# A change to a kernel

A Trainium2 kernel in raw Bass. Each change is traced through the code before it is run; then its result is given, and at the end why.

## The inputs

From the reference program:

~~~python
kernel_name = 'mk_decoder_preln_d1_seqx_r8_6e1b73'
~~~

The reference program's inputs, by name, type and shape:

~~~text
x: float32 [8, 128, 512]
ctx_4096: float32 [8, 128, 512]
itok_BxS2_0_2047: int32 [8, 128]
L0_attn_Wq_down: float32 [512, 64]
L0_attn_Wq_up: float32 [64, 512]
L0_attn_Wq_rope: float32 [512, 8192]
L0_attn_Wkv_down: float32 [512, 64]
L0_attn_Wk_up: float32 [64, 512]
L0_attn_Wv_up: float32 [64, 512]
L0_attn_Wk_rope: float32 [512, 64]
L0_attn_Wo: float32 [512, 512]
L0_xattn_Wq: float32 [512, 512]
L0_xattn_Wk: float32 [512, 128]
L0_xattn_Wv: float32 [512, 128]
L0_xattn_Wo: float32 [512, 512]
L0_ffn_gate_w: float32 [8, 512]
L0_ffn_base_w: float32 [512, 512]
L0_ffn_base_b: float32 [512]
L0_ffn_lora_A: float32 [8, 16, 512]
L0_ffn_lora_B: float32 [8, 512, 16]
~~~

## The kernel

This version passes the check below. Parts that the changes do not touch are left out, as marked.

~~~python
import math
from contextlib import ExitStack
import concourse.bass as bass
from concourse import mybir
F32 = mybir.dt.float32
F16 = mybir.dt.float16
I32 = mybir.dt.int32
ALU = mybir.AluOpType
ACT = mybir.ActivationFunctionType
AX = mybir.AxisListType
P = 128
B, S, DM = 8, 128, 512
TOK = B * S
KT = DM // P
HALF = TOK // 2
EPS = 1e-5
WS = 256.0
H, HD, RD, LAT = 128, 4, 64, 64
GH = 4
NG = H // GH
HT = H // KT
GW = GH * RD
CR = 3 * HD
CROW = RD
MROW = RD + GH * CR
MS = 16.0
ATT_SCALE = float(HD + RD) ** -0.5
VC = HD + 1
XH, NKV, XD_, THETA = 32, 8, 16, 10000.0
REP = XH // NKV
HF = XD_ // 2
XT_H = P // XD_
XS = float(XD_) ** -0.5
XVC = XD_ + 1
KW = NKV * XD_
XROW = P // 2
X3 = 3 * XD_
UQ, UC = XT_H // 2, XT_H // 2 + XT_H // REP
NU = B * KT
TWO_PI = (6.28125, 0.0019340515136718750, 1.2556659146e-06)
MAGIC = 1.5 * 2 ** 23
E, R, SCALING = 8, 16, 2.0
AG = E * R + E
def build(nc, x, ctxT, pos, wdkr, wup, wqr, wo, xwq, xwkv, xwo, bw, ag, lb, bb, out):
    es = ExitStack()
    with es:
        def sem(name):
            return es.enter_context(nc.semaphore(name))
        top = [(nc.sbuf_base + 63) // 64 * 64]
        size = {F32: 4, F16: 2, I32: 4}
        def sb(name, shape, dt=F32):
            n = size[dt]
            for s in shape[1:]:
                n *= s
            at = top[0]
            top[0] = at + (n + 63) // 64 * 64
            return nc.alloc_sbuf_tensor_at(name, shape, dt, offset=at)
        xs = sb("xs", [P, B, DM])
        ident = sb("ident", [P, P])
# ... lines 60 to 82 left out
        before = sb("before", [P, E, E])
# ... lines 84 to 89 left out
        QC = sb("QC", [P, 2, 2, GH, HALF], F16)
        t2_at = top[0]
        QS = sb("QS", [P, 2, 2, GH, HALF], F16)
        KC = sb("KC", [P, 2, TOK], F16)
        KS = sb("KS", [P, TOK], F16)
        pr_at = top[0]
        PR = sb("PR", [P, B, GH * S])
        v_at = top[0]
        V = sb("V", [P, B, H, VC])
        Vg = sb("Vg", [P, 2, B, 32])
        os_at = top[0]
        OS = sb("OS", [P, 2, GH * S])
# ... lines 102 to 118 left out
        CS = sb("CS", [P, 2, TOK], F16)
        assert top[0] <= os_at + 2 * GH * S * 4
        top[0] = end1 - 4 * KT * TOK * 2
        U = sb("U", [P, KT, TOK])
        SU = sb("SU", [P, KT, TOK])
# ... lines 124 to 135 left out
        bias = sb("bias", [P, DM])
# ... lines 137 to 145 left out
        kst = sb("kst", [P, 2, NKV, 2, XROW], F16)
# ... lines 147 to 149 left out
        Al = sb("Al", [P, 3, 2, KT, S], F16)
        rt = sb("rt", [P, 2, DM])
        qr = sb("qr", [P, DM])
        KQ = sb("KQ", [P, 2, UC, S], F16)
        xvz = sb("xvz", [P, B, NKV, 32])
        xm = sb("xm", [P, 4, REP])
        XP = sb("XP", [P, 4, REP, S])
        XPT = sb("XPT", [P, 4, REP, S])
        OW = sb("OW", [P, 2 * S])
        rz = sb("rz", [P, XT_H])
        O2 = sb("O2", [P, 2, DM])
# ... lines 161 to 170 left out
        PS = es.enter_context(nc.psum_tensor("PS", [P, 8, 512], F32))
        PT16 = PS[:, 0, :].bitcast(F16)
        YD = nc.dram_tensor("q_content_parts", [H, CR, TOK], F16, kind="Internal").ap()
        XD = nc.dram_tensor("k_content_parts", [H, CR, TOK], F16, kind="Internal").ap()
        OD = nc.dram_tensor("head_outputs", [NG, GH * VC, GH, B, S], F32, kind="Internal").ap()
# ... lines 176 to 200 left out
        s_kv, s_kvo, s_kvr, s_kx = sem("kv_ready"), sem("kv_out"), sem("k_roped"), sem("k_spread")
# ... lines 202 to 209 left out
        s_xvz, s_ow, s_bk = sem("xv_zeros"), sem("xo_copied"), sem("xo_turned")
        s_xqa, s_qst, s_kst = sem("xq_added"), sem("xq_high"), sem("xk_parts")
        s_xt, s_kq = sem("kq_turned"), sem("kq_out")
        s_s, s_xm, s_ex, s_pt = sem("xs_ready"), sem("xmax_ready"), sem("xexp_ready"), sem("pT_ready")
        s_pe = [sem("pT_out0"), sem("pT_out1")]
        s_xo, s_xon = sem("xo_ready"), sem("xo_out")
        s_ot, s_oT, s_oTl, s_o2, s_x2 = sem("oT_ready"), sem("oT_high"), sem("oT_low"), sem("o2_ready"), sem("x2_ready")
        s_xb, s_lg, s_ge = sem("bias_added"), sem("low_ready"), sem("low_out")
# ... lines 218 to 220 left out
        EARLY = 6
        FIRST, LAST = -2 * KT, (B + 3) * KT - 3
        bQ, bA, bB, bM, bO = (0, 1), (2, 3), (4, 5), 6, 7
        def base_bank(v):
            return bF[1] if v < B - 2 else 2 + v % 2
        bT = (0, 1, 6, 7)
        block = es.enter_context(nc.Block())
        def latents(CS, KS):
            return [(CS[:, w], 2 + t, RD * w, t) for w in range(2) for t in range(2)] + \
                [(KS, 4 + t, RD * t, t) for t in range(2)]
        def looped(eng, step, first, last):
            with eng.Fori(0, (last - first + 1) // 2) as i:
                step(2 * i + first, 1)
                step(2 * i + first + 1, 0)
        def spelled(step, first, last):
            for g in range(first, last + 1):
                step(g, g % 2)
        def reached(g, first, behind=0):
            return not isinstance(g, int) or first <= g < NG + behind
        @block.sync
        def _(sp):
# ... lines 242 to 255 left out
            def store(T):
                sp.wait_ge(s_uh, 4 * (T + 1))
                sp.wait_ge(s_ul, 4 * (T + 1))
                for p, (q, k) in enumerate([(0, 2), (0, 3), (1, 2)]):
                    for D, w in ((YD, q), (XD, k)):
                        sp.dma_start(D[HT * T:HT * (T + 1), HD * p:HD * (p + 1), :],
                                     stg[:, w, T, :]).then_inc(s_yx[T > 0], 16)
            def contents(g, par):
                if not isinstance(g, int) or g >= 2:
                    sp.wait_ge(s_b, 8 * (g - 1))
                for j in range(GH):
                    r = CROW + CR * j
                    sp.dma_start(QC[r:r + CR, par, :, j, :], YD[bass.ds(g * GH + j, 1)].rearrange("h r k -> (h r) k")
                                 ).then_inc(s_y[par], 16)
                sp.dma_start(KC[CROW:MROW, par, :], XD[bass.ds(g * GH, GH)].rearrange("h r k -> (h r) k")
                             ).then_inc(s_y[par], 16)
            def q_again(g, par, t):
                sp.wait_ge(s_qh, 8 * g + 4 * (t + 1))
                sp.dma_start(QS[RD:P, par, t], QC[0:RD, par, t]).then_inc(s_qd[t], 16)
            def maxima(g, par, t):
                sp.wait_ge(s_me, 2 * g + t + 1)
                sp.dma_start(QC[MROW:MROW + 1, par, t], mT[:, t, :]).then_inc(s_md[t], 16)
            def outputs(g, t):
                sp.wait_ge(s_oe, 2 * g + t + 1)
                for b in range(4):
                    sp.dma_start(OD[bass.ds(g, 1), :, :, 4 * t + b, :].rearrange("a r j q -> (a r) j q"),
                                 OS[32 * b:32 * b + GH * VC, t, :]).then_inc(s_od[t], 16)
# ... lines 283 to 302 left out
            def gather(T, j):
                for t in range(2):
                    sp.wait_ge(s_od[t], 64 * (T + 1) * NG // KT)
                src = OD[T * NG // KT:(T + 1) * NG // KT].rearrange("g r j b q -> g r j (b q)")
                rows = slice(j * P // GH, (j + 1) * P // GH)
                sums = src[:, VC * j + HD:VC * (j + 1), j, :].to_broadcast([NG // KT, HD, TOK])
                sp.dma_start(U[rows, T, :], src[:, VC * j:VC * j + HD, j, :]).then_inc(s_ud[T], 16)
                sp.dma_start(SU[rows, T, :], sums).then_inc(s_ud[T], 16)
# ... lines 311 to 331 left out
            sp.wait_ge(s_q, 4 * NG)
            sp.dma_start(lb_sb[:], lb).then_inc(s_ffn, 16)
            sp.dma_start(bias[:], bb.to_broadcast([P, DM])).then_inc(s_ffn, 16)
            for b in range(B):
                sp.wait_ge(s_x3, b + 1)
                sp.dma_start(out[b], xs[:, b, :]).then_inc(s_out, 16)
            sp.wait_ge(s_out, 16 * B)
        @block.gpsimd
        def _(pool):
            nc.gpsimd.memset(ident[:], 0.0).then_inc(s_pch, 1)
            pool.wait_ge(s_pch, 1)
            nc.gpsimd.affine_select(out=ident[:], in_=ident[:], compare_op=ALU.not_equal, fill=1.0,
                                    base=0, pattern=[[-1, P]], channel_multiplier=1).then_inc(s_id, 1)
# ... lines 345 to 349 left out
            nc.gpsimd.memset(before[:], 1.0).then_inc(s_con, 1)
            pool.wait_ge(s_con, 1)
            nc.gpsimd.affine_select(out=before[:], in_=before[:], compare_op=ALU.is_gt, fill=0.0, base=0,
                                    pattern=[[1, E], [-1, E]], channel_multiplier=0).then_inc(s_con, 1)
            pool.wait_ge(n_var[0], 1)
            nc.gpsimd.tensor_tensor(rstd[:, 0], rstd[:, 0], power[:].to_broadcast([P, B]), ALU.pow).then_inc(n_sd[0], 1)
            pool.wait_ge(n_sd[0], 1)
            nc.gpsimd.memset(QC[RD:P], 0.0).then_inc(s_zero, 1)
            pool.wait_ge(s_zero, 1)
            nc.gpsimd.memset(KC[96:P], MS).then_inc(s_zero, 1)
            pool.wait_ge(s_zero, 2)
            nc.gpsimd.memset(Vg[:], 0.0).then_inc(s_zero, 1)
            pool.wait_ge(s_zero, 3)
            def split(g, par):
                if not isinstance(g, int) or g >= 2:
                    pool.wait_ge(s_q, 4 * (g - 1))
                pool.wait_ge(s_w[par], 8 * (g - par) + 16)
                scale = wscale[:].to_broadcast([P, KT, GW])
                nc.gpsimd.tensor_tensor(Wh[:, par], Wraw[:, par], scale, ALU.mult).then_inc(s_pch, 1)
                pool.wait_ge(s_pch, 2 * g + 2)
                nc.gpsimd.tensor_tensor(Wraw[:, par], Wraw[:, par], scale, ALU.mult).then_inc(s_pch, 1)
                pool.wait_ge(s_pch, 2 * g + 3)
                nc.gpsimd.tensor_tensor(Wl[:, par], Wraw[:, par], Wh[:, par], ALU.subtract).then_inc(s_ws, 1)
            def values(g, par):
                if not isinstance(g, int) or g >= 2:
                    pool.wait_ge(s_pv, 2 * (g - 1))
                nc.gpsimd.tensor_copy(
                    Vg[:, par, :, 0:GH * VC],
                    V[:].rearrange("p b h c -> p b (h c)")[:, :, bass.ds(g * (GH * VC), GH * VC)]).then_inc(s_vg, 1)
            split(0, 0)
            split(1, 1)
            pool.wait_ge(s_ce, 6)
            for i in range(2):
                nc.gpsimd.tensor_copy(KC[0:RD, i, :], KS[0:RD, :]).then_inc(s_kc, 1)
            pool.wait_ge(s_kv, B)
            nc.gpsimd.memset(V[:, :, :, HD], 1.0).then_inc(s_zero, 1)
            pool.wait_ge(s_uv, B)
            pool.wait_ge(s_zero, 4)
            values(0, 0)
            def step(g, par):
                if reached(g, 2, 1):
                    values(g - 1, 1 - par)
                if reached(g, 1, -1):
                    split(g + 1, 1 - par)
            spelled(step, 1, 2)
            looped(pool, step, 3, 30)
            spelled(step, 31, NG)
            pool.wait_ge(s_pv, 2 * NG)
            nc.gpsimd.tensor_copy(id16[:], ident[:])
            nc.gpsimd.memset(kst[:], 0.0)
            nc.gpsimd.memset(xvz[:], 0.0).then_inc(s_xvz, 1)
            nc.gpsimd.memset(qst[:], 0.0).then_inc(s_kx, 1)
            pool.wait_ge(s_xvz, 1)
            nc.gpsimd.tensor_copy(xvz[:, :, :, 0:XVC], xv[:]).then_inc(s_xvz, 1)
            pool.wait_ge(s_kx, 1)
            def inverse(n, b):
                if 0 <= b < B:
                    pool.wait_ge(n_var[n], b + 1)
                    nc.gpsimd.tensor_tensor(rstd[:, n, b:b + 1], rstd[:, n, b:b + 1], power[:], ALU.pow).then_inc(n_sd[n], 1)
            pool.wait_ge(s_ffn, 80)
            for u in range(FIRST, LAST):
                b, r = (u + 1) // KT, (u + 1) % KT
                if r == 0 and 0 <= b - 2 < B:
                    v = b - 2
                    pool.wait_ge(n_xn[2], v + 1)
                    nc.gpsimd.tensor_tensor(xs[:, v, :], xs[:, v, :], bias[:], ALU.add).then_inc(s_xb, 1)
                if r == 1 and 0 <= b + 1 < B:
                    v = b + 1
                    pool.wait_ge(s_xqp, v + 1)
                    if v >= 2:
                        pool.wait_ge(s_xt, KT * (v - 1))
                    q, t = (w.rearrange("p (h d) -> p h d", d=XD_) for w in (qr[:], rt[:, 0]))
                    part = [qst[:, v % 2, :, XD_ * i:XD_ * (i + 1)] for i in range(3)]
                    t1 = rt[:, 1].rearrange("p (h d) -> p h d", d=XD_)
                    nc.gpsimd.tensor_tensor(part[0], t, t1, ALU.add).then_inc(s_qst, 1)
                    nc.gpsimd.tensor_tensor(part[1], t, t1, ALU.add)
                    pool.wait_ge(s_qst, v + 1)
                    pool.wait_ge(s_xqa, v + 1)
                    nc.gpsimd.tensor_tensor(part[2], q, part[0], ALU.subtract).then_inc(s_xqr, 1)
                if r == 2:
                    inverse(1, b + 2)
                if r == 2 and 0 <= b + 2 < B:
                    v = b + 2
                    if v >= 2:
                        pool.wait_ge(s_xt, KT * (v - 1))
                    k = krc[:, v, :, None, :].to_broadcast([P, NKV, 2, XD_])
                    part = [kst[:, v % 2, :, :, XD_ * i:XD_ * (i + 1)] for i in range(3)]
                    nc.gpsimd.tensor_copy(part[0], k).then_inc(s_kst, 1)
                    nc.gpsimd.tensor_copy(part[2], k)
                    pool.wait_ge(s_kst, 2 * v + 1)
                    nc.gpsimd.tensor_tensor(part[1], k, part[0], ALU.subtract).then_inc(s_kst, 1)
                if r == 3:
                    inverse(2, b - 1)
        @block.scalar
        def _(act):
            act.wait_ge(s_wd, 16)
            nc.scalar.activation(wd_h[:], wd_raw[:], ACT.Copy, scale=WS).then_inc(s_wdh, 1)
            act.wait_ge(s_kw, 16)
            nc.scalar.activation(kvw_h[:], kvw_raw[:], ACT.Copy, scale=WS).then_inc(s_kvh, 1)
            for b in range(B):
                act.wait_ge(n_tp[0], b + 1)
                nc.scalar.activation(XTh[:, :, b * S:(b + 1) * S],
                                     PS[:, bT[b % 4], :].rearrange("p (k s) -> p k s", k=KT), ACT.Copy).then_inc(n_th[0], 1)
            for k in range(KT):
                act.wait_ge(s_ctx[k], 16)
                nc.scalar.activation(CTh[:, k], ctx_raw[:, k], ACT.Copy).then_inc(s_kvh, 1)
            act.wait_ge(s_up, 16)
            nc.scalar.activation(up_h[:], up[:], ACT.Copy, scale=WS).then_inc(s_wdh, 1)
            for n, (to, bank, r, t) in enumerate(latents(CS, KS)):
                act.wait_ge(s_c, (1, 2, 2, 2, 3, 4)[n])
                nc.scalar.activation(to[0:RD, t * HALF:(t + 1) * HALF], PS[r:r + RD, bank, :], ACT.Copy,
                                     scale=1 / WS).then_inc(s_ce, 1)
            act.wait_ge(s_con, 2)
            for b in range(B):
# ... lines 464 to 469 left out
                nc.scalar.activation(krc[:, b], kv[:, 0], ACT.Copy, scale=1 / WS)
                nc.scalar.activation(xv[:, b, :, 0:XD_], kv[:, 1], ACT.Copy, scale=1 / WS).then_inc(s_kvo, 1)
            for u in range(16):
                act.wait_ge(s_u, u + 1)
                T, w, t = u // 4, u // 2 % 2, u % 2
                nc.scalar.activation(stg[:, 2 * w, T, t * HALF:(t + 1) * HALF], PS[:, bT[u % 4], :],
                                     ACT.Copy, scale=1 / WS).then_inc(s_uh, 1)
            act.wait_ge(s_zero, 4)
            for b in range(B):
                act.wait_ge(s_u, 17 + b)
                nc.scalar.activation(V[:, b, :, 0:HD], PS[:, bT[b % 4], :].rearrange("p (h d) -> p h d", d=HD),
                                     ACT.Copy, scale=1 / WS).then_inc(s_uv, 1)
            act.wait_ge(s_kvr, B)
            def q_high(g, par, c):
                t, p = c // 2, c % 2
                if c == 0 and (not isinstance(g, int) or g >= 2):
                    act.wait_ge(s_b, 8 * (g - 1))
                act.wait_ge(s_q, 4 * g + c + 1)
                for h in range(2):
                    nc.scalar.activation(QC[0:RD, par, t, 2 * p + h, :],
                                         PS[RD * h:RD * (h + 1), bQ[c % 2], :], ACT.Copy, scale=1 / WS).then_inc(s_qh, 1)
            def exps(g, b):
                act.wait_ge(s_b, 8 * g + b + 1)
                if not isinstance(g, int) or g >= 1:
                    act.wait_ge(s_pv, 2 * g - 1 + b // 4)
                nc.scalar.activation(PR[:, b, :], PS[:, bB[b % 2], :], ACT.Exp, scale=ATT_SCALE).then_inc(s_e, 1)
            def o_out(g, t):
                act.wait_ge(s_pv, 2 * g + t + 1)
                if not isinstance(g, int) or g >= 1:
                    act.wait_ge(s_od[t], 64 * g)
                nc.scalar.activation(OS[:, t, :], PS[:, bO, :], ACT.Copy).then_inc(s_oe, 1)
            def step(g, par):
                for t in range(2):
# ... lines 503 to 521 left out
            for h, w in ((Wxh, wx_raw), (woh, xwo_sb), (bwh, bw_raw), (agh, ag_raw)):
                nc.scalar.activation(h[:], w[:], ACT.Copy, scale=WS).then_inc(s_xh, 1)
            def norm_high(n, b, bank, used):
                if 0 <= b < B:
                    act.wait_ge(n_tp[n], b + 1)
                    if b >= 2:
                        act.wait_ge(used, b - 1)
                    nc.scalar.activation(Ah[:, n, b % 2], PS[:, bank, :].rearrange("p (k s) -> p k s", k=KT),
                                         ACT.Copy).then_inc(n_th[n], 1)
            def probs_out(u, h):
                act.wait_ge(s_pt, 2 * u + h + 1)
                if u >= 2:
                    act.wait_ge(s_xo, u - 1)
                nc.scalar.activation(XPT[:, (2 * u + h) % 4].rearrange("p j q -> p (j q)"), PS[:, 4 + h, :],
                                     ACT.Copy).then_inc(s_pe[h], 1)
            def exp_half(n):
                act.wait_ge(s_xm, n + 1)
                if n >= 4:
                    act.wait_ge(s_pt, n - 3)
                for j in range(REP):
                    last = nc.scalar.activation(XP[:, n % 4, j], PS[:, 2 + n % 2, j * S:(j + 1) * S], ACT.Exp,
                                                bias=xm[:, n % 4, j:j + 1])
                last.then_inc(s_ex, 1)
            def turned_out(u):
                if 0 <= u + 2 < NU:
                    v = u + 2
                    act.wait_ge(s_xt, v + 1)
                    if v >= 2:
                        act.wait_ge(s_s, 2 * (v - 1))
                    nc.scalar.activation(KQ[:, v % 2].rearrange("p c s -> p (c s)"), PT16[:, 0:UC * S], ACT.Copy).then_inc(s_kq, 1)
            for u in range(FIRST, LAST):
                b, r = (u + 1) // KT, (u + 1) % KT
                turned_out(u)
                if r == 1 and 0 <= b - 3 < B:
                    v = b - 3
                    act.wait_ge(s_lt, v + 1)
                    if v >= 2:
                        act.wait_ge(s_f, v - 1)
                    nc.scalar.activation(lowT[:, v % 2], PS[:, 0, 3 * S:], ACT.Copy, scale=WS).then_inc(s_lT, 1)
                if r == 3 and 0 <= b - 2 < B:
                    act.wait_ge(s_gx, b - 1)
                    nc.scalar.activation(ex[:], ex[:], ACT.Exp).then_inc(s_gy, 1)
                if r == 1:
                    norm_high(2, b - 2, bF[0], s_f)
                if r == 2 and 0 <= b - 2 < B:
                    v = b - 2
                    act.wait_ge(s_lg, v + 1)
                    if v >= 2:
                        act.wait_ge(s_lt, v - 1)
                    nc.scalar.activation(low[:, v % 2, :], PS[:, bF[1], 0:AG], ACT.Copy, scale=1 / WS).then_inc(s_ge, 1)
                if r == 2 and 0 <= b - 1 < B:
                    v = b - 1
# ... lines 574 to 577 left out
                                         ).then_inc(s_oT, 1)
                if r == 3:
                    norm_high(1, b + 2, bF[0], s_xq)
                if 0 <= u < NU and r % 2 == 1:
                    probs_out(u, 0)
                if 0 <= u - 1 < NU:
                    act.wait_ge(s_xo, u)
                    if u >= 2:
                        act.wait_ge(s_bk, u - 1)
                    nc.scalar.activation(OW[:], PS[:, 1, 0:2 * S], ACT.Copy).then_inc(s_ow, 1)
                if 0 <= u + 1 < NU:
                    exp_half(2 * u + 2)
                if 0 <= u < NU:
                    probs_out(u, 1)
                if 0 <= u + 1 < NU:
                    exp_half(2 * u + 3)
        @block.vector
        def _(dve):
            chain = [0]
            def link(ins):
                chain[0] += 1
                ins.then_inc(s_dch, 1)
                dve.wait_ge(s_dch, chain[0])
# ... lines 601 to 645 left out
            def rope(q, t, nh, b, co, si):
                q = q.rearrange("p (h a f) -> p h a f", a=2, f=HF)
                t = [t[:, i, :].rearrange("p (h a f) -> p h a f", a=2, f=HF) for i in range(2)]
                nc.vector.tensor_tensor(t[0], q, co[:, b, None, None, :].to_broadcast([P, nh, 2, HF]), ALU.mult)
                nc.vector.tensor_tensor(t[1][:, :, 0, :], q[:, :, 1, :], si[:, b, 0, None, :].to_broadcast([P, nh, HF]), ALU.mult)
                return nc.vector.tensor_tensor(t[1][:, :, 1, :], q[:, :, 0, :], si[:, b, 1, None, :].to_broadcast([P, nh, HF]), ALU.mult)
# ... lines 652 to 674 left out
            def q_low(g, par, c):
                t, p = c // 2, c % 2
                for h in range(2):
                    dve.wait_ge(s_qh, 8 * g + 2 * c + h + 1)
                    j = 2 * p + h
                    nc.vector.scalar_tensor_tensor(QS[0:RD, par, t, j, :], PS[RD * h:RD * (h + 1), bQ[c % 2], :], 1 / WS,
                                                   QC[0:RD, par, t, j, :], ALU.mult, ALU.subtract).then_inc(s_ql, 1)
            def row_max(g, par, b):
                dve.wait_ge(s_a, 8 * g + b + 1)
                nc.vector.tensor_reduce(mneg[:, par, b // 4, :, b % 4],
                                        PS[:, bA[b % 2], :].rearrange("p (j k) -> p j k", j=GH),
                                        AX.X, ALU.max, negate=True).then_inc(s_m, 1)
            def max_out(g, t):
                dve.wait_ge(s_mt, 2 * g + t + 1)
                if not isinstance(g, int) or g >= 1:
                    dve.wait_ge(s_md[t], 16 * g)
                nc.vector.tensor_scalar(mT[:, t, :], PS[0:16, bM, 0:S], 1 / MS, None, ALU.mult).then_inc(s_me, 1)
            def step(g, par):
                if reached(g, 1, 1):
# ... lines 694 to 709 left out
            def piece(g, n):
                if isinstance(g, int) and g >= 13 and (g - 13) % 8 < 3 and (g - 13) // 8 < KT - 1:
                    m = 3 * ((g - 13) % 8) + n
                    if m < B:
                        normalise((g - 13) // 8, m)
            def normalise(T, b):
                sl = slice(b * S, (b + 1) * S)
                dve.wait_ge(s_ud[T], 32 * GH)
                link(nc.vector.reciprocal(SU[:, T, sl], SU[:, T, sl]))
                nc.vector.tensor_tensor(U[:, T, sl], U[:, T, sl], SU[:, T, sl], ALU.mult).then_inc(s_un, 1)
# ... lines 720 to 729 left out
            def norm_stats(n, b):
                if 0 <= b < B:
                    link(nc.vector.bn_stats(stats[:, n, :], xs[:, b, :]))
                    link(nc.vector.bn_aggr(mv[:, n, b, :], stats[:, n, :]))
                    nc.vector.tensor_scalar(rstd[:, n, b:b + 1], mv[:, n, b, 1:2], EPS, None, ALU.add).then_inc(n_var[n], 1)
            def norm_rows(n, b):
                if 0 <= b < B:
                    dve.wait_ge(n_sd[n], b + 1)
                    if b >= 2:
                        dve.wait_ge(n_tp[n], b - 1)
                    nc.vector.tensor_scalar(pn[:, n, b % 2], xs[:, b, :], mv[:, n, b, 0:1], rstd[:, n, b:b + 1],
                                            ALU.subtract, ALU.mult).then_inc(n_xn[n], 1)
            def norm_low(n, b, bank):
                if 0 <= b < B:
                    dve.wait_ge(n_th[n], b + 1)
                    nc.vector.tensor_tensor(Al[:, n, b % 2], PS[:, bank, :].rearrange("p (k s) -> p k s", k=KT),
                                            Ah[:, n, b % 2], ALU.subtract).then_inc(n_tl[n], 1)
            def x_max(n):
                dve.wait_ge(s_s, n + 1)
                if n >= 4:
                    dve.wait_ge(s_ex, n - 3)
                nc.vector.tensor_reduce(xm[:, n % 4], PS[:, 2 + n % 2, :].rearrange("p (j k) -> p j k", j=REP),
                                        AX.X, ALU.max, negate=True).then_inc(s_xm, 1)
            def p_turned(n):
                dve.wait_ge(s_pt, n + 1)
                if n >= 4:
                    dve.wait_ge(s_xo, n // 2 - 1)
                nc.vector.tensor_copy(XPT[:, n % 4].rearrange("p j q -> p (j q)"), PS[:, 4, :]).then_inc(s_pe[0], 1)
            def x_outputs(u):
                b, t = u // KT, u % KT
                dve.wait_ge(s_bk, u + 1)
                if t == 0 and b >= 2:
                    dve.wait_ge(s_ot, b - 1)
                o = PS[:, 1, 2 * S:4 * S].rearrange("p (i g h c) -> p i g h c", i=2, g=2, h=2)
                link(nc.vector.reciprocal(rz[:].rearrange("p (g i h) -> p i g h", g=2, h=2), o[:, :, :, :, XD_]))
                to = O2[:, b % 2, t * P:(t + 1) * P].rearrange("p (g i h d) -> p g i h d", g=2, i=2, h=2)
                by = rz[:].rearrange("p (g i h) -> p g i h", g=2, i=2)
                for i in range(2):
                    last = nc.vector.tensor_tensor(to[:, :, i], o[:, i, :, :, 0:XD_],
                                                   by[:, :, i, :, None].to_broadcast([P, 2, 2, XD_]), ALU.mult)
                last.then_inc(s_xon, 1)
                dve.wait_ge(s_xon, u + 1)
            def gate_first(b):
                dve.wait_ge(s_ge, b + 1)
                lg = low[:, b % 2, E * R:AG]
                link(nc.vector.tensor_reduce(mx[:], lg, AX.X, ALU.max))
                nc.vector.tensor_scalar(ex[:], lg, mx[:], None, ALU.subtract).then_inc(s_gx, 1)
                one, other = lg[:, :, None].to_broadcast([P, E, E]), lg[:, None, :].to_broadcast([P, E, E])
                nc.vector.tensor_tensor(gt[:], other, one, ALU.is_gt)
                link(nc.vector.tensor_tensor(eq[:], other, one, ALU.is_equal))
                link(nc.vector.tensor_tensor(eq[:], eq[:], before[:], ALU.mult))
                link(nc.vector.tensor_tensor(gt[:], gt[:], eq[:], ALU.add))
                link(nc.vector.tensor_reduce(rank[:], gt[:], AX.X, ALU.add))
            def gate_last(b):
                dve.wait_ge(s_gy, b + 1)
                link(nc.vector.scalar_tensor_tensor(ex[:], rank[:], 1.5, ex[:], ALU.is_lt, ALU.mult))
                link(nc.vector.tensor_reduce(mx[:], ex[:], AX.X, ALU.add))
                link(nc.vector.reciprocal(mx[:], mx[:]))
                link(nc.vector.tensor_scalar(ex[:], ex[:], mx[:], SCALING, ALU.mult, ALU.mult))
                l = low[:, b % 2, 0:E * R].rearrange("p (e r) -> p e r", r=R)
                nc.vector.tensor_tensor(l, l, ex[:, :, None].to_broadcast([P, E, R]), ALU.mult).then_inc(s_lw, 1)
                dve.wait_ge(s_lw, b + 1)
            def x1(v):
                dve.wait_ge(s_o1, v + 1)
                nc.vector.tensor_tensor(xs[:, v, :], xs[:, v, :], PS[:, v % EARLY, :], ALU.add).then_inc(s_x1, 1)
            x1(0)
            dve.wait_ge(s_x1, 1)
            for u in range(FIRST, LAST):
                b, r = (u + 1) // KT, (u + 1) % KT
                if 0 <= u + 1 < NU:
                    x_max(2 * u + 2)
                if r == 1:
                    norm_low(2, b - 2, bF[0])
                    if 0 <= b - 3 < B:
# ... lines 804 to 812 left out
                                            O2h[:, v % 2], ALU.subtract).then_inc(s_oTl, 1)
                if r == 3:
                    norm_low(1, b + 2, bF[0])
                if 0 <= u + 1 < NU:
                    x_max(2 * u + 3)
                if r == 3:
                    if 0 <= b - 1 < B:
                        v = b - 1
                        dve.wait_ge(s_o2, v + 1)
                        nc.vector.scalar_tensor_tensor(xs[:, v, :], PS[:, bF[1], :], 1 / WS, xs[:, v, :],
                                                       ALU.mult, ALU.add).then_inc(s_x2, 1)
                        dve.wait_ge(s_x2, v + 1)
                if 0 <= u < NU and r % 2 == 0:
                    p_turned(2 * u)
                if 0 <= u - 1 < NU:
                    x_outputs(u - 1)
                if r == 0:
# ... lines 830 to 867 left out
        def _(pe):
            mm = nc.tensor.matmul
            def parts(bank, xh, xl, wh, wl, c0, c1, start=True, stop=True):
                for k in range(KT):
                    for n, (xt, wt) in enumerate([(xh, wh), (xh, wl), (xl, wh)]):
                        last = mm(PS[:, bank, 0:c1 - c0], xt[:, k], wt[:, k, c0:c1],
                                  start=(start and k == 0 and n == 0), stop=(stop and k == KT - 1 and n == 2))
                return last
# ... lines 876 to 955 left out
            def max_turn(g, par, t):
                pe.wait_ge(s_m, 8 * g + 4 * t + 4)
                if not isinstance(g, int) or g >= 1 or t >= 1:
                    pe.wait_ge(s_me, 2 * g + t)
                nc.tensor.transpose(PS[0:16, bM, 0:S], mneg[:, par, t].rearrange("p j b -> p (j b)"), ident[:]).then_inc(s_mt, 1)
            def scores(g, par, b):
                t = b // 4
                if b % 4 == 0:
                    pe.wait_ge(s_md[t], 16 * (g + 1))
                    pe.wait_ge(s_qd[t], 16 * (g + 1))
                    pe.wait_ge(s_ql, 8 * g + 4 * t + 4)
                if not isinstance(g, int) or g >= 1 or b >= 2:
                    pe.wait_ge(s_e, 8 * g + b - 1)
                mm(PS[:, bB[b % 2], :].rearrange("p (j q) -> p j q", j=GH), KC[0:MROW + 1, par, b * S:(b + 1) * S],
                   QC[0:MROW + 1, par, t, :, b % 4 * S:(b % 4 + 1) * S], start=True, stop=False)
                mm(PS[:, bB[b % 2], :].rearrange("p (j q) -> p j q", j=GH), KS[:, b * S:(b + 1) * S],
                   QS[:, par, t, :, b % 4 * S:(b % 4 + 1) * S], start=False, stop=True).then_inc(s_b, 1)
            def weigh(g, par, t):
                pe.wait_ge(s_e, 8 * g + 4 * t + 4)
                if t == 0:
                    pe.wait_ge(s_vg, g + 1)
                if not isinstance(g, int) or g >= 1 or t >= 1:
                    pe.wait_ge(s_oe, 2 * g + t)
                for b in range(4):
                    last = mm(PS[32 * b:32 * (b + 1), bO, :], Vg[:, par, 4 * t + b, :], PR[:, 4 * t + b, :],
                              start=True, stop=True)
                last.then_inc(s_pv, 1)
# ... lines 983 to 1012 left out
            def g_is(g, n):
                return isinstance(g, int) and g == n
            def output(v, T):
                pe.wait_ge(s_un, B * T + v + 1)
                last = mm(PS[:, v % EARLY, :], U[:, T, v * S:(v + 1) * S], wo_sb[:, T, :], start=(T == 0), stop=(T == KT - 1))
                if T == KT - 1:
                    last.then_inc(s_o1, 1)
# ... lines 1020 to 1028 left out
                        output(v, T)
            for v in range(3):
                output(v, KT - 1)
            pe.wait_ge(s_kx, 1)
            pe.wait_ge(s_xvz, 2)
            pe.wait_ge(s_xl, 4)
            pe.wait_ge(s_ffn, 80)
            def base(v):
                parts(base_bank(v), Ah[:, 2, v % 2], Al[:, 2, v % 2], bwh, bwl, 0, DM, stop=False)
            last_read = {}
            def take(bank, sem, value):
                if bank in last_read:
                    pe.wait_ge(*last_read[bank])
                last_read[bank] = (sem, value)
            def turn(u):
                b, t = u // KT, u % KT
                if u >= 1:
                    pe.wait_ge(s_kq, u)
                if t == 0:
                    pe.wait_ge(s_xqr, b + 1)
                q = qst[:, b % 2].rearrange("p h r -> p (h r)")
                k = kst[:, b % 2].rearrange("p h a r -> p (h a r)")
                for c in range(UC):
                    src = q[:, (t * UQ + c) * P:(t * UQ + c + 1) * P] if c < UQ else \
                        k[:, (t * (UC - UQ) + c - UQ) * P:(t * (UC - UQ) + c - UQ + 1) * P]
                    last = nc.tensor.transpose(PT16[:, c * S:(c + 1) * S], src, id16[:])
                last.then_inc(s_xt, 1)
            def x_scores(n):
                u = n // 2
                pe.wait_ge(s_kq, u + 1)
                if n >= 2:
                    pe.wait_ge(s_ex, n - 1)
                r = XROW * (n % 2)
                for j in range(REP):
                    last = mm(PS[:, 2 + n % 2, j * S:(j + 1) * S], KQ[r:r + X3, u % 2, j], KQ[r:r + X3, u % 2, UQ + 2 * j // REP],
                              start=True, stop=True)
                last.then_inc(s_s, 1)
            def turn_probs(n):
                pe.wait_ge(s_ex, n + 1)
                if n >= 2:
                    pe.wait_ge(s_pe[n % 2], n // 2)
                for j in range(REP):
                    last = nc.tensor.transpose(PS[:, 4 + n % 2, j * S:(j + 1) * S], XP[:, n % 4, j], ident[:])
                last.then_inc(s_pt, 1)
            def x_weigh(u):
                b, t = u // KT, u % KT
                if u >= 1:
                    pe.wait_ge(s_xon, u)
                for h in range(2):
                    pe.wait_ge(s_pe[h], u + 1)
                for g in range(2):
                    for h in range(2):
                        r = 32 * (2 * g + h)
                        last = mm(PS[r:r + 32, 1, 0:2 * S], xvz[:, b, 2 * t + g, :], XPT[:, (2 * u + h) % 4, 2 * g:2 * g + 2],
                                  start=True, stop=True)
                last.then_inc(s_xo, 1)
            def x_back(u):
                pe.wait_ge(s_ow, u + 1)
                for i in range(2):
                    last = nc.tensor.transpose(PS[:, 1, (2 + i) * S:(3 + i) * S], OW[:, i * S:(i + 1) * S], ident[:])
                last.then_inc(s_bk, 1)
            def norm_turn(n, b, bank):
                if 0 <= b < B:
                    pe.wait_ge(n_xn[n], b + 1)
                    take(bank, n_tl[n], b + 1)
                    for k in range(KT):
                        last = nc.tensor.transpose(PS[:, bank, k * S:(k + 1) * S], pn[:, n, b % 2, k * P:(k + 1) * P], ident[:])
                    last.then_inc(n_tp[n], 1)
            for u in range(FIRST, LAST):
                b, r = (u + 1) // KT, (u + 1) % KT
                if u == -2:
                    pe.wait_ge(s_x1, B)
                if 0 <= u - 2 < NU:
                    x_back(u - 2)
                if r == 1 and 0 <= b - 3 < B:
                    v = b - 3
                    pe.wait_ge(s_lw, v + 1)
                    pe.wait_ge(s_kq, min(u + 2, NU))
                    nc.tensor.transpose(PS[:, 0, 3 * S:], low[:, v % 2, 0:E * R], ident[:]).then_inc(s_lt, 1)
                if 0 <= u + 2 < NU:
                    turn(u + 2)
                if r == 0:
                    if 0 <= b + 1 < B:
                        v = b + 1
                        pe.wait_ge(n_tl[1], v + 1)
                        take(bF[0], s_xqp, v + 1)
                        parts(bF[0], Ah[:, 1, v % 2], Al[:, 1, v % 2], Wxh, Wxl, 0, DM).then_inc(s_xq, 1)
                if r == 1:
                    if 0 <= b - 3 < B:
# ... lines 1118 to 1121 left out
                        pe.wait_ge(s_lT, v + 1)
                        mm(PS[:, base_bank(v), :], lowT[:, v % 2], lb_sb[:], start=False, stop=True).then_inc(s_f, 1)
                    norm_turn(2, b - 2, bF[0])
                if r == 2:
# ... lines 1126 to 1153 left out
                        pe.wait_ge(s_x1, v - EARLY + 1)
                        for T in range(KT):
                            output(v, T)
                for h in range(2):
                    if 0 <= u < NU:
                        turn_probs(2 * u + h)
                    if 0 <= u + 1 < NU:
                        x_scores(2 * u + 2 + h)
                    if h == 0 and 0 <= u - 1 < NU:
                        x_weigh(u - 1)
def kernel(**inputs):
    import numpy as np
    import concourse.bacc as bacc
    from concourse.bass_utils import run_bass_kernel_spmd
    a = {k: np.asarray(v) for k, v in inputs.items()}
    rows = lambda w: np.ascontiguousarray(w.reshape(KT, P, -1).transpose(1, 0, 2))
    arrays = {
        "x": a["x"],
        "ctxT": rows(a["ctx_4096"].reshape(TOK, DM).T),
        "pos": np.ascontiguousarray(a["itok_BxS2_0_2047"].T),
        "wdkr": rows(np.concatenate([a["L0_attn_Wq_down"], a["L0_attn_Wkv_down"], a["L0_attn_Wk_rope"]], 1)),
        "wup": np.ascontiguousarray(np.stack([np.concatenate([a[f"L0_attn_W{w}_up"]] * 2, 0) for w in "qkv"], 1)),
        "wqr": np.ascontiguousarray(a["L0_attn_Wq_rope"].reshape(KT, P, NG, GW).transpose(2, 1, 0, 3)),
        "wo": rows(a["L0_attn_Wo"].reshape(KT, NG // KT, GH, HD, DM).transpose(0, 2, 1, 3, 4).reshape(DM, DM)),
        "xwq": rows(a["L0_xattn_Wq"]),
        "xwkv": rows(np.concatenate([a["L0_xattn_Wk"], a["L0_xattn_Wv"]], 1)),
        "xwo": rows(a["L0_xattn_Wo"]),
        "bw": rows(a["L0_ffn_base_w"].T),
        "ag": rows(np.concatenate([a["L0_ffn_lora_A"].reshape(P, DM).T, a["L0_ffn_gate_w"].T], 1)),
        "lb": np.ascontiguousarray(a["L0_ffn_lora_B"].transpose(0, 2, 1).reshape(P, DM)),
        "bb": a["L0_ffn_base_b"].reshape(1, DM),
    }
    nc = bacc.Bacc("TRN2", target_bir_lowering=False, num_devices=1)
    args = [nc.dram_tensor("in_" + k, v.shape, mybir.dt.from_np(v.dtype), kind="ExternalInput").ap() for k, v in arrays.items()]
    out = nc.dram_tensor("y", (B, S, DM), F32, kind="ExternalOutput").ap()
    build(nc, *args, out)
    r = run_bass_kernel_spmd(nc, [{"in_" + k: np.ascontiguousarray(v) for k, v in arrays.items()}], core_ids=[0])
    return r.results[0]["y"]
~~~

## The check

Each version is built for the chip and then run in the instruction-level simulator with its race detector on. The run must end, and the outputs must be finite and agree with the reference within bounds. A version can fail by a data race, a semaphore race, a deadlock, NaN or inf, wrong values, a read of memory that it has not written, or a refusal by the build. The simulator fills memory that was never written with NaN and refuses most reads of bytes that still belong to an earlier tile.

## Change 1, to the kernel above

~~~diff
--- before.py
+++ after.py
@@ -150,11 +150,11 @@
         Al = sb("Al", [P, 3, 2, KT, S], F16)
         rt = sb("rt", [P, 2, DM])
         qr = sb("qr", [P, DM])
-        KQ = sb("KQ", [P, 2, UC, S], F16)
+        KQ = sb("KQ", [P, 4, UC, S], F16)
         xvz = sb("xvz", [P, B, NKV, 32])
-        xm = sb("xm", [P, 4, REP])
-        XP = sb("XP", [P, 4, REP, S])
-        XPT = sb("XPT", [P, 4, REP, S])
+        xm = sb("xm", [P, 2, 2 * REP])
+        xmT = sb("xmT", [2 * REP, 2, S], F16)
+        XPT = sb("XPT", [P, 2, 2, REP * S])
         OW = sb("OW", [P, 2 * S])
         rz = sb("rz", [P, XT_H])
         O2 = sb("O2", [P, 2, DM])
@@ -210,8 +210,9 @@
         s_xvz, s_ow, s_bk = sem("xv_zeros"), sem("xo_copied"), sem("xo_turned")
         s_xqa, s_qst, s_kst = sem("xq_added"), sem("xq_high"), sem("xk_parts")
         s_xt, s_kq = sem("kq_turned"), sem("kq_out")
-        s_s, s_xm, s_ex, s_pt = sem("xs_ready"), sem("xmax_ready"), sem("xexp_ready"), sem("pT_ready")
-        s_pe = [sem("pT_out0"), sem("pT_out1")]
+        s_s, s_xm, s_ex = sem("xs_ready"), sem("xmax_ready"), sem("xexp_ready")
+        s_xmt, s_xme, s_xmd = sem("xmax_turned"), sem("xmax_out"), [sem("xmax_in0"), sem("xmax_in1")]
+        s_st = sem("scores_by_key_ready")
         s_xo, s_xon = sem("xo_ready"), sem("xo_out")
         s_ot, s_oT, s_oTl, s_o2, s_x2 = sem("oT_ready"), sem("oT_high"), sem("oT_low"), sem("o2_ready"), sem("x2_ready")
         s_xb, s_lg, s_ge = sem("bias_added"), sem("low_ready"), sem("low_out")
@@ -332,9 +333,20 @@
             sp.wait_ge(s_q, 4 * NG)
             sp.dma_start(lb_sb[:], lb).then_inc(s_ffn, 16)
             sp.dma_start(bias[:], bb.to_broadcast([P, DM])).then_inc(s_ffn, 16)
-            for b in range(B):
+            def x_maxima(u):
+                sp.wait_ge(s_xme, u + 1)
+                for h in range(2):
+                    row = XROW * h + X3
+                    sp.dma_start(KQ[row:row + 1, u % 4, 0:UQ, :], xmT[REP * h:REP * (h + 1), u % 2, :]).then_inc(s_xmd[u % 2], 16)
+            def result(b):
                 sp.wait_ge(s_x3, b + 1)
                 sp.dma_start(out[b], xs[:, b, :]).then_inc(s_out, 16)
+            for u in range(NU):
+                x_maxima(u)
+                if u % KT == KT - 1 and u // KT >= 3:
+                    result(u // KT - 3)
+            for b in range(B - 3, B):
+                result(b)
             sp.wait_ge(s_out, 16 * B)
         @block.gpsimd
         def _(pool):
@@ -396,12 +408,14 @@
             spelled(step, 31, NG)
             pool.wait_ge(s_pv, 2 * NG)
             nc.gpsimd.tensor_copy(id16[:], ident[:])
-            nc.gpsimd.memset(kst[:], 0.0)
+            nc.gpsimd.memset(kst[:], 0.0).then_inc(s_kx, 1)
             nc.gpsimd.memset(xvz[:], 0.0).then_inc(s_xvz, 1)
             nc.gpsimd.memset(qst[:], 0.0).then_inc(s_kx, 1)
+            pool.wait_ge(s_kx, 2)
+            nc.gpsimd.memset(kst[:, :, :, :, X3], MS).then_inc(s_kx, 1)
             pool.wait_ge(s_xvz, 1)
             nc.gpsimd.tensor_copy(xvz[:, :, :, 0:XVC], xv[:]).then_inc(s_xvz, 1)
-            pool.wait_ge(s_kx, 1)
+            pool.wait_ge(s_kx, 3)
             def inverse(n, b):
                 if 0 <= b < B:
                     pool.wait_ge(n_var[n], b + 1)
@@ -528,27 +542,25 @@
                         act.wait_ge(used, b - 1)
                     nc.scalar.activation(Ah[:, n, b % 2], PS[:, bank, :].rearrange("p (k s) -> p k s", k=KT),
                                          ACT.Copy).then_inc(n_th[n], 1)
-            def probs_out(u, h):
-                act.wait_ge(s_pt, 2 * u + h + 1)
-                if u >= 2:
-                    act.wait_ge(s_xo, u - 1)
-                nc.scalar.activation(XPT[:, (2 * u + h) % 4].rearrange("p j q -> p (j q)"), PS[:, 4 + h, :],
-                                     ACT.Copy).then_inc(s_pe[h], 1)
-            def exp_half(n):
-                act.wait_ge(s_xm, n + 1)
-                if n >= 4:
-                    act.wait_ge(s_pt, n - 3)
-                for j in range(REP):
-                    last = nc.scalar.activation(XP[:, n % 4, j], PS[:, 2 + n % 2, j * S:(j + 1) * S], ACT.Exp,
-                                                bias=xm[:, n % 4, j:j + 1])
-                last.then_inc(s_ex, 1)
+            def x_max_out(u):
+                if 0 <= u < NU:
+                    act.wait_ge(s_xmt, u + 1)
+                    if u >= 2:
+                        act.wait_ge(s_xmd[u % 2], 32 * (u // 2))
+                    nc.scalar.activation(xmT[:, u % 2, :], PS[0:2 * REP, 0, 3 * S:], ACT.Copy, scale=1 / MS).then_inc(s_xme, 1)
+            def x_exps(u, h):
+                if 0 <= u < NU:
+                    act.wait_ge(s_st, 2 * u + h + 1)
+                    if u >= 2:
+                        act.wait_ge(s_xo, u - 1)
+                    nc.scalar.activation(XPT[:, u % 2, h], PS[:, 4 + h, :], ACT.Exp).then_inc(s_ex, 1)
             def turned_out(u):
                 if 0 <= u + 2 < NU:
                     v = u + 2
                     act.wait_ge(s_xt, v + 1)
-                    if v >= 2:
-                        act.wait_ge(s_s, 2 * (v - 1))
-                    nc.scalar.activation(KQ[:, v % 2].rearrange("p c s -> p (c s)"), PT16[:, 0:UC * S], ACT.Copy).then_inc(s_kq, 1)
+                    if v >= 4:
+                        act.wait_ge(s_st, 2 * (v - 3))
+                    nc.scalar.activation(KQ[:, v % 4].rearrange("p c s -> p (c s)"), PT16[:, 0:UC * S], ACT.Copy).then_inc(s_kq, 1)
             for u in range(FIRST, LAST):
                 b, r = (u + 1) // KT, (u + 1) % KT
                 turned_out(u)
@@ -578,19 +590,14 @@
                                          ).then_inc(s_oT, 1)
                 if r == 3:
                     norm_high(1, b + 2, bF[0], s_xq)
-                if 0 <= u < NU and r % 2 == 1:
-                    probs_out(u, 0)
+                x_max_out(u + 1)
+                x_exps(u, 0)
                 if 0 <= u - 1 < NU:
                     act.wait_ge(s_xo, u)
                     if u >= 2:
                         act.wait_ge(s_bk, u - 1)
                     nc.scalar.activation(OW[:], PS[:, 1, 0:2 * S], ACT.Copy).then_inc(s_ow, 1)
-                if 0 <= u + 1 < NU:
-                    exp_half(2 * u + 2)
-                if 0 <= u < NU:
-                    probs_out(u, 1)
-                if 0 <= u + 1 < NU:
-                    exp_half(2 * u + 3)
+                x_exps(u, 1)
         @block.vector
         def _(dve):
             chain = [0]
@@ -745,16 +752,12 @@
                     nc.vector.tensor_tensor(Al[:, n, b % 2], PS[:, bank, :].rearrange("p (k s) -> p k s", k=KT),
                                             Ah[:, n, b % 2], ALU.subtract).then_inc(n_tl[n], 1)
             def x_max(n):
+                u, h = n // 2, n % 2
                 dve.wait_ge(s_s, n + 1)
-                if n >= 4:
-                    dve.wait_ge(s_ex, n - 3)
-                nc.vector.tensor_reduce(xm[:, n % 4], PS[:, 2 + n % 2, :].rearrange("p (j k) -> p j k", j=REP),
+                if u >= 2:
+                    dve.wait_ge(s_xmt, u - 1)
+                nc.vector.tensor_reduce(xm[:, u % 2, REP * h:REP * (h + 1)], PS[:, 2 + h, :].rearrange("p (j k) -> p j k", j=REP),
                                         AX.X, ALU.max, negate=True).then_inc(s_xm, 1)
-            def p_turned(n):
-                dve.wait_ge(s_pt, n + 1)
-                if n >= 4:
-                    dve.wait_ge(s_xo, n // 2 - 1)
-                nc.vector.tensor_copy(XPT[:, n % 4].rearrange("p j q -> p (j q)"), PS[:, 4, :]).then_inc(s_pe[0], 1)
             def x_outputs(u):
                 b, t = u // KT, u % KT
                 dve.wait_ge(s_bk, u + 1)
@@ -796,8 +799,6 @@
             dve.wait_ge(s_x1, 1)
             for u in range(FIRST, LAST):
                 b, r = (u + 1) // KT, (u + 1) % KT
-                if 0 <= u + 1 < NU:
-                    x_max(2 * u + 2)
                 if r == 1:
                     norm_low(2, b - 2, bF[0])
                     if 0 <= b - 3 < B:
@@ -813,8 +814,9 @@
                                             O2h[:, v % 2], ALU.subtract).then_inc(s_oTl, 1)
                 if r == 3:
                     norm_low(1, b + 2, bF[0])
-                if 0 <= u + 1 < NU:
-                    x_max(2 * u + 3)
+                if 0 <= u + 2 < NU:
+                    x_max(2 * u + 4)
+                    x_max(2 * u + 5)
                 if r == 3:
                     if 0 <= b - 1 < B:
                         v = b - 1
@@ -822,8 +824,6 @@
                         nc.vector.scalar_tensor_tensor(xs[:, v, :], PS[:, bF[1], :], 1 / WS, xs[:, v, :],
                                                        ALU.mult, ALU.add).then_inc(s_x2, 1)
                         dve.wait_ge(s_x2, v + 1)
-                if 0 <= u < NU and r % 2 == 0:
-                    p_turned(2 * u)
                 if 0 <= u - 1 < NU:
                     x_outputs(u - 1)
                 if r == 0:
@@ -1029,7 +1029,7 @@
                         output(v, T)
             for v in range(3):
                 output(v, KT - 1)
-            pe.wait_ge(s_kx, 1)
+            pe.wait_ge(s_kx, 3)
             pe.wait_ge(s_xvz, 2)
             pe.wait_ge(s_xl, 4)
             pe.wait_ge(s_ffn, 80)
@@ -1044,6 +1044,8 @@
                 b, t = u // KT, u % KT
                 if u >= 1:
                     pe.wait_ge(s_kq, u)
+                if u >= 2:
+                    pe.wait_ge(s_xme, u - 1)
                 if t == 0:
                     pe.wait_ge(s_xqr, b + 1)
                 q = qst[:, b % 2].rearrange("p h r -> p (h r)")
@@ -1053,33 +1055,41 @@
                         k[:, (t * (UC - UQ) + c - UQ) * P:(t * (UC - UQ) + c - UQ + 1) * P]
                     last = nc.tensor.transpose(PT16[:, c * S:(c + 1) * S], src, id16[:])
                 last.then_inc(s_xt, 1)
-            def x_scores(n):
-                u = n // 2
+            def x_rough(u):
                 pe.wait_ge(s_kq, u + 1)
-                if n >= 2:
-                    pe.wait_ge(s_ex, n - 1)
-                r = XROW * (n % 2)
+                if u >= 1:
+                    pe.wait_ge(s_xm, 2 * u)
                 for j in range(REP):
-                    last = mm(PS[:, 2 + n % 2, j * S:(j + 1) * S], KQ[r:r + X3, u % 2, j], KQ[r:r + X3, u % 2, UQ + 2 * j // REP],
-                              start=True, stop=True)
-                last.then_inc(s_s, 1)
-            def turn_probs(n):
-                pe.wait_ge(s_ex, n + 1)
-                if n >= 2:
-                    pe.wait_ge(s_pe[n % 2], n // 2)
-                for j in range(REP):
-                    last = nc.tensor.transpose(PS[:, 4 + n % 2, j * S:(j + 1) * S], XP[:, n % 4, j], ident[:])
-                last.then_inc(s_pt, 1)
+                    for h in range(2):
+                        r = XROW * h
+                        last = mm(PS[:, 2 + h, j * S:(j + 1) * S], KQ[r:r + X3, u % 4, j], KQ[r:r + X3, u % 4, UQ + 2 * j // REP],
+                                  start=True, stop=True)
+                        if j == REP - 1:
+                            last.then_inc(s_s, 1)
+            def x_max_turn(u):
+                pe.wait_ge(s_xm, 2 * u + 2)
+                pe.wait_ge(s_kq, min(u + 2, NU))
+                nc.tensor.transpose(PS[0:2 * REP, 0, 3 * S:], xm[:, u % 2], ident[:]).then_inc(s_xmt, 1)
+            def x_scores(u):
+                pe.wait_ge(s_xmd[u % 2], 32 * (u // 2 + 1))
+                if u >= 1:
+                    pe.wait_ge(s_ex, 2 * u)
+                for g in range(2):
+                    for h in range(2):
+                        r = XROW * h
+                        last = mm(PS[:, 4 + h, 2 * g * S:2 * (g + 1) * S].rearrange("p (c q) -> p c q", c=2),
+                                  KQ[r:r + X3 + 1, u % 4, UQ + g], KQ[r:r + X3 + 1, u % 4, 2 * g:2 * g + 2], start=True, stop=True)
+                        if g == 1:
+                            last.then_inc(s_st, 1)
             def x_weigh(u):
                 b, t = u // KT, u % KT
                 if u >= 1:
                     pe.wait_ge(s_xon, u)
-                for h in range(2):
-                    pe.wait_ge(s_pe[h], u + 1)
+                pe.wait_ge(s_ex, 2 * u + 2)
                 for g in range(2):
                     for h in range(2):
                         r = 32 * (2 * g + h)
-                        last = mm(PS[r:r + 32, 1, 0:2 * S], xvz[:, b, 2 * t + g, :], XPT[:, (2 * u + h) % 4, 2 * g:2 * g + 2],
+                        last = mm(PS[r:r + 32, 1, 0:2 * S], xvz[:, b, 2 * t + g, :], XPT[:, u % 2, h, 2 * g * S:2 * (g + 1) * S],
                                   start=True, stop=True)
                 last.then_inc(s_xo, 1)
             def x_back(u):
@@ -1098,15 +1108,16 @@
                 b, r = (u + 1) // KT, (u + 1) % KT
                 if u == -2:
                     pe.wait_ge(s_x1, B)
-                if 0 <= u - 2 < NU:
-                    x_back(u - 2)
                 if r == 1 and 0 <= b - 3 < B:
                     v = b - 3
                     pe.wait_ge(s_lw, v + 1)
                     pe.wait_ge(s_kq, min(u + 2, NU))
+                    pe.wait_ge(s_xme, min(u + 1, NU))
                     nc.tensor.transpose(PS[:, 0, 3 * S:], low[:, v % 2, 0:E * R], ident[:]).then_inc(s_lt, 1)
                 if 0 <= u + 2 < NU:
                     turn(u + 2)
+                if 0 <= u - 2 < NU:
+                    x_back(u - 2)
                 if r == 0:
                     if 0 <= b + 1 < B:
                         v = b + 1
@@ -1154,13 +1165,14 @@
                         pe.wait_ge(s_x1, v - EARLY + 1)
                         for T in range(KT):
                             output(v, T)
-                for h in range(2):
-                    if 0 <= u < NU:
-                        turn_probs(2 * u + h)
-                    if 0 <= u + 1 < NU:
-                        x_scores(2 * u + 2 + h)
-                    if h == 0 and 0 <= u - 1 < NU:
-                        x_weigh(u - 1)
+                if 0 <= u + 2 < NU:
+                    x_rough(u + 2)
+                if 0 <= u + 1 < NU:
+                    x_max_turn(u + 1)
+                if 0 <= u < NU:
+                    x_scores(u)
+                if 0 <= u - 1 < NU:
+                    x_weigh(u - 1)
 def kernel(**inputs):
     import numpy as np
     import concourse.bacc as bacc
~~~

### Trace

**Step 1. The hunks.**
- Storage: KQ goes from 2 slots to 4. xm becomes [P,2,8]. XP goes and xmT [8,2,S] F16 comes. XPT becomes [P,2,2,512].
- Semaphores: s_pt and s_pe go. s_xmt, s_xme, s_xmd[2] and s_st come.
- sync: `x_maxima(u)` writes one KQ row per half. `result(b)` is interleaved with it.
- gpsimd: kst column X3 = 48 is set to MS, and s_kx now counts to 3.
- scalar: `x_max_out` and `x_exps` replace `probs_out` and `exp_half`. `turned_out` uses slot v % 4.
- vector: `x_max` moves to two units ahead of the trip and `p_turned` goes.
- tensor: `turn` gains a wait on s_xme. `x_rough`, `x_max_turn` and a key-major `x_scores` come. `x_back` moves behind the low-rank transpose and `turn`.

**Step 2. Space.** KQ adds 2·6·128·2 = 3072 B, xmT adds 512 B, and XP frees 8192 B. XPT stays at 8192 B and xm at 64 B. The net is 4608 B less. xvz and xm move up 3072 B; their overlays depend on the left-out allocation lines (124 to 147), which cannot be checked here.

**Step 3. Does the arithmetic hold?** UQ = 4 and UC = 6. Chunk j holds two heads, at partitions 0 and 64. The head's maximum is at xm column 4h+j, so the transpose gives row 4h+j. The DMA takes rows 4h to 4h+3 into partition 64h+48, chunks 0 to 3. The key side there is MS = 16 and the query side is −max/16, so the 49-row product adds −max for that query. Rounding to F16 shifts all keys of one query alike and cancels in the normalisation. The values match.

**Step 4. Layout and legality.** `x_scores` puts keys on partitions: columns 2gS to 2(g+1)S of bank 4+h take query chunks 2g and 2g+1 against KQ chunk UQ+g. `x_weigh` reads the same columns of XPT, with keys as the contraction. The row tiles start at 0 and 64 with 49 rows. The two row tiles go to banks 4 and 5 (2 and 3 in `x_rough`), so they never share a bank, which the Trainium skill's PSUM page forbids for two row tiles at once. The DMA moves 512 elements on each side, and ACT, not DMA, reads PSUM.

**Step 5. kst.** The order is memset of kst, memset of qst, `pool.wait_ge(s_kx, 2)`, the MS column, then `pool.wait_ge(s_kx, 3)`. The later parts write columns 0 to 47 only. PE waits for 3, so the first `turn` sees the column.

**Step 6. Bank 0.** PT16 uses 768 F16 = 1536 B and the maxima use the last 512 B, in the same bank, so ordering is needed.
- At trip u, `turn(u+2)` waits for s_kq ≥ u+2 and s_xme ≥ u+1: both ACT reads are over.
- `x_max_turn(u+1)` waits for s_kq ≥ u+3: the read of `turn(u+2)` is over.
- The low transpose at r == 1 waits for s_kq and `pe.wait_ge(s_xme, min(u + 1, NU))`. Its ACT read ends before `pe.wait_ge(s_lT, v + 1)`, which PE meets before `x_max_turn`.

At u = 30 no `turn` runs. Does `x_max_turn(31)` overwrite unread maxima of unit 30? `x_back(28)` just before waits for s_ow ≥ 29, and ACT issues that copy after `x_max_out(30)`; the Trainium skill's TensorE page calls ACT strict FIFO, and the read of unit 30 stands ahead of it. That covers the tail.

**Step 7. KQ slots.** `turned_out` for v = 4 waits for s_st ≥ 2, both halves of `x_scores(0)`. PE had already waited there for s_xmd, so the DMA rows of unit 0 have landed too. The DMA of unit u follows s_xme, which follows s_xmt, which follows s_kq ≥ u+2 (32 at the end); row 48 is overwritten after the copy. `x_rough` reads rows 0 to 47 and 64 to 111 only.

**Step 8. Semaphore s_xmd.** Each unit adds 32. `x_max_out(2)` waits for s_xmd[0] ≥ 32 before xmT slot 0 is reused, so the DMAs of unit 2 cannot start earlier. PE waits for 32·(u//2+1), a full count, as the DMA page requires. Two DMAs share the count, but only their sum is waited on.

**Step 9. xm, XPT and score banks.** `x_max` of unit u waits for s_xmt ≥ u−1, so unit u−2 has been turned. `x_rough(u)` waits for s_xm ≥ 2u. `x_scores(u)` waits for s_ex ≥ 2u. `x_exps(u, h)` waits for s_xo ≥ u−1. Each slot is free when written.

**Step 10. Can the engines lock?** Take u = 12.
- ACT: `turned_out` needs s_xt 15 and s_st 22. `x_max_out(13)` needs s_xmt 14, from PE trip 12. `x_exps(12,0)` needs `x_scores(12)`, whose DMA came from ACT trip 11. The OW copy needs s_xo 12, from PE trip 12.
- PE: `x_rough(14)` needs s_kq 15 and s_xm 28, `x_max_turn(13)` needs s_xm 28, both from DVE trip 11. `x_weigh(11)` needs s_xon 11, from DVE trip 11, whose s_bk 11 is `x_back(10)` in PE trip 12, ahead of it.

No cycle among these. SP: after `x_maxima(15)` it waits for s_x3 ≥ 1; PE issues that s_f in trip 12, so maxima 16 are not held by a later trip.

**Step 11. The moved `x_back`.** At r == 1 PE now waits for s_lw before `x_back(u-2)`. DVE trip u−1 waits in `x_outputs(u-2)` for that very `x_back`. If `gate_last` were called after that point, the two would lock. Its call is in the left-out DVE lines (804 to 812 or 830 to 867). ACT supplies s_gy at r == 3, so a call at the end of the r == 3 trip is possible and would be early enough. The printed lines do not settle this.

**Step 12. First trip.** DVE trip −2 now waits for `x_rough(0)`, behind `pe.wait_ge(s_x1, B)`. The later x1 calls are left out as well, so whether all eight precede that point is also open.

**Step 13. Weighing.** No printed line shows a fault. The riskiest new access is the transpose of maxima into bank 0, closed by `pe.wait_ge(s_kq, min(u + 2, NU))` together with the s_xme waits. The leading alternative is a deadlock through the moved `x_back`, and after it a shifted overlay. The forecast is a pass.

Verdict before the run: it passes the check (chance of passing: 66 in 100).

### Result

The version passed the check. It also gave the right result on a Trainium2 chip.

## Why change 1 passed

A near version failed with a semaphore race:

~~~text
SemaphoreRace: PE (I-6503) waits for semaphore $211 xmax_in >= 32, which can be met by SP (I-1410) (incremented it to 16), SP (I-1411) (incremented it to 32) and also by SP (I-1411) (incremented it to 32), SP (I-1413) (incremented it to 48): on hardware the wait may pass after either.
~~~

From that version to this one:

~~~diff
--- before.py
+++ after.py
@@ -212,5 +212,5 @@
         s_xt, s_kq = sem("kq_turned"), sem("kq_out")
         s_s, s_xm, s_ex = sem("xs_ready"), sem("xmax_ready"), sem("xexp_ready")
-        s_xmt, s_xme, s_xmd = sem("xmax_turned"), sem("xmax_out"), sem("xmax_in")
+        s_xmt, s_xme, s_xmd = sem("xmax_turned"), sem("xmax_out"), [sem("xmax_in0"), sem("xmax_in1")]
         s_st = sem("scores_by_key_ready")
         s_xo, s_xon = sem("xo_ready"), sem("xo_out")
@@ -338,5 +338,5 @@
                 for h in range(2):
                     row = XROW * h + X3
-                    sp.dma_start(KQ[row:row + 1, u % 4, 0:UQ, :], xmT[REP * h:REP * (h + 1), u % 2, :]).then_inc(s_xmd, 16)
+                    sp.dma_start(KQ[row:row + 1, u % 4, 0:UQ, :], xmT[REP * h:REP * (h + 1), u % 2, :]).then_inc(s_xmd[u % 2], 16)
             def result(b):
                 sp.wait_ge(s_x3, b + 1)
@@ -547,5 +547,5 @@
                     act.wait_ge(s_xmt, u + 1)
                     if u >= 2:
-                        act.wait_ge(s_xmd, 32 * (u - 1))
+                        act.wait_ge(s_xmd[u % 2], 32 * (u // 2))
                     nc.scalar.activation(xmT[:, u % 2, :], PS[0:2 * REP, 0, 3 * S:], ACT.Copy, scale=1 / MS).then_inc(s_xme, 1)
             def x_exps(u, h):
@@ -1072,5 +1072,5 @@
                 nc.tensor.transpose(PS[0:2 * REP, 0, 3 * S:], xm[:, u % 2], ident[:]).then_inc(s_xmt, 1)
             def x_scores(u):
-                pe.wait_ge(s_xmd, 32 * (u + 1))
+                pe.wait_ge(s_xmd[u % 2], 32 * (u // 2 + 1))
                 if u >= 1:
                     pe.wait_ge(s_ex, 2 * u)
~~~

The place most easily broken is the handover of the DMA-written maxima to the tensor engine. `x_max_turn(1)` precedes `x_scores(0)` in PE order, and `x_max_out(1)` has no s_xmd wait. So unit 1's two DMAs may be in flight while `x_scores(0)` waits for unit 0's.

With the near version's single semaphore, `pe.wait_ge(s_xmd, 32 * (u + 1))` asks for 32 at u = 0. The message says that I-1410 with I-1411 can meet this, and so can I-1411 with I-1413. I-1413 is likely unit 1's first DMA. The wait could then pass with one of unit 0's rows missing from KQ.

The passing version gives neighbouring units separate counts: `.then_inc(s_xmd[u % 2], 16)`. On one parity, `act.wait_ge(s_xmd[u % 2], 32 * (u // 2))` holds back unit u's maxima, and so its DMAs, until both DMAs of unit u−2 have landed. Only one unit's pair can then add to that count, and `32 * (u // 2 + 1)` needs both.

The deciding rule is in the message, and in the DMA page of the Trainium skill: DMAs in flight together must not share a semaphore when a wait is meant for only some of them. The near version on a chip: not run.

The trace in hindsight. The forecast was right. Step 8 decided it: each unit adds 32 on its parity's semaphore, and `x_max_out(2)` waits for s_xmd[0] ≥ 32 before unit 2's DMAs can start. It did not say that units 0 and 1 may be in flight together, which is why the split is needed.

Steps 11 and 12 left the call sites of `gate_last` and `x1` open, and step 2 left the overlays open, all on left-out lines; the passing run settles these for this version. Step 10's line on SP and s_x3 also rested on a left-out increment. No second fault was named.

To carry over. When a change passes DMA results through a double buffer, check whether the next unit's DMAs can start both before the wait for this unit's is met and before this unit's DMAs have all landed. If they can, give them a separate semaphore and let its reuse wait for the full earlier count, or hold them back until this unit's DMAs have all landed.
